# A change to a kernel

A Trainium2 kernel in Tile for eight cores. Each change is traced through the code before it is run; then its result is given, and at the end why.

## The inputs

From the reference program:

~~~python
kernel_name = 'mk_flamingo_gated_d1_seqx_r8_34ac9a'
~~~

The reference program's inputs, by name, type and shape, before any split over the cores:

~~~text
x: bfloat16 [16, 128, 256]
ctx_2048: bfloat16 [16, 128, 256]
g_xattn: bfloat16 [1]
g_ffn: bfloat16 [1]
L0_xattn_ssm_kernel: bfloat16 [16, 256]
L0_xattn_D: bfloat16 [16]
L0_ffn_w_norm: bfloat16 [256]
L0_ffn_w_router: bfloat16 [256, 32]
L0_ffn_w_gate: bfloat16 [32, 256, 176]
L0_ffn_w_up: bfloat16 [32, 256, 176]
L0_ffn_w_down: bfloat16 [32, 176, 256]
L0_ffn_sw_gate: bfloat16 [256, 704]
L0_ffn_sw_up: bfloat16 [256, 704]
L0_ffn_sw_down: bfloat16 [704, 256]
L0_ffn_w_shared_gate: bfloat16 [256, 1]
~~~

## The kernel

This version passes the check below.

~~~python
from concourse import mybir, bass
from concourse.masks import make_identity
BF = mybir.dt.bfloat16
F32 = mybir.dt.float32
F16 = mybir.dt.float16
U16 = mybir.dt.uint16
U8 = mybir.dt.uint8
I32 = mybir.dt.int32
ALU = mybir.AluOpType
ACT = mybir.ActivationFunctionType
ALL = ("core_a", "core_b", "hbm")
FT = [(0, 128), (128, 128), (256, 128), (384, 128), (512, 128), (640, 64)]
def bc(a, dim, n):
    shp = list(a.shape)
    shp[dim] = n
    return a.broadcast_to(shp)
def input_shard_spec():
    return {
        "x": (None, ALL, None),
        "ctx_2048": (None, ALL, None),
        "L0_xattn_ssm_kernel": (ALL, None),
        "L0_xattn_D": (ALL,),
        "L0_ffn_w_gate": (ALL, None, None),
        "L0_ffn_w_up": (ALL, None, None),
        "L0_ffn_w_down": (ALL, None, None),
    }
def kernel(tc, ins, outs):
    nc = tc.nc
    out = outs[0]
    G = [list(range(8))]
    pid = nc.partition_id()
    def kernel(sb, cp, psum_mm, psum_tr, psum_acc, every, mall, yall, fin):
        v, s, g, te, sy = nc.vector, nc.scalar, nc.gpsimd, nc.tensor, nc.sync
        def T(shape, dt=BF, name=None, pool=sb):
            return pool.tile(shape, dt, name=name)
        def mm(name="mm"):
            return psum_mm.tile([128, 512], F32, name=name, tag="mm")
        def tr(shape, dt, name="tr"):
            return psum_tr.tile(shape, dt, name=name, tag="tr")
        def acc(name="acc"):
            return psum_acc.tile([128, 512], F32, name=name, tag="acc")
        rows = lambda a, t: a[:, :, :].rearrange("b r l -> (b r) l")[t * 128:(t + 1) * 128, :]
        rows2 = lambda a: a[:, :, :].rearrange("b r l -> (b r) l").rearrange("(t p) l -> p t l", t=2)
        kp = nc.dram_tensor("kp", [2, 384], BF)
        ka = kp.ap()
        ctx_sb = T([128, 2, 256], name="ctx_sb")
        x_sb = T([128, 2, 256], name="x_sb")
        wz = T([128, 512], name="wz")
        Dsb = T([128, 2], name="Dsb")
        gg = T([128, 2], name="gg")
        Tk = T([128, 2, 256], name="Tk")
        wr = T([128, 2, 33], name="wr")
        wn = T([128, 2], name="wn")
        swg = T([128, 2, 704], name="swg")
        swu = T([128, 2, 704], name="swu")
        swd = T([128, 6, 256], name="swd")
        wg = T([128, 4, 2, 176], name="wg")
        wu = T([128, 4, 2, 176], name="wu")
        wd = T([88, 4, 2, 256], name="wd")
        dum = T([128, 2], F32, name="dum")
        sy.dma_start(out=ctx_sb[:], in_=rows2(ins["ctx_2048"]))
        s.dma_start(out=ka[:, 128:384], in_=ins["L0_xattn_ssm_kernel"][:, :])
        zer = T([2, 128], name="zer")
        v.memset(zer[:], 0.0)
        sy.dma_start(out=x_sb[:], in_=rows2(ins["x"]))
        sy.dma_start(out=ka[:, 0:128], in_=zer[:])
        sy.dma_start(out=Dsb[:], in_=bc(ins["L0_xattn_D"][:].unsqueeze(0), 0, 128))
        sy.dma_start(out=gg[:, 0:1], in_=bc(ins["g_xattn"][:].unsqueeze(0), 0, 128))
        sy.dma_start(out=gg[:, 1:2], in_=bc(ins["g_ffn"][:].unsqueeze(0), 0, 128))
        sy.dma_start(out=Tk[:], in_=bass.AP(tensor=ka.tensor, offset=ka.offset + 1, ap=[[1, 128], [384, 2], [1, 256]]))
        sy.dma_start(out=wr[:, :, 0:32], in_=ins["L0_ffn_w_router"][:, :].rearrange("(k p) e -> p k e", k=2))
        sy.dma_start(out=wr[:, :, 32:33], in_=ins["L0_ffn_w_shared_gate"][:, :].rearrange("(k p) e -> p k e", k=2))
        sy.dma_start(out=wn[:], in_=ins["L0_ffn_w_norm"][:].rearrange("(k p) -> p k", k=2))
        sy.dma_start(out=swg[:], in_=ins["L0_ffn_sw_gate"][:, :].rearrange("(k p) f -> p k f", k=2))
        sy.dma_start(out=swu[:], in_=ins["L0_ffn_sw_up"][:, :].rearrange("(k p) f -> p k f", k=2))
        sd = ins["L0_ffn_sw_down"]
        sy.dma_start(out=swd[:, 0:5, :], in_=sd[0:640, :].rearrange("(k p) d -> p k d", k=5))
        sy.dma_start(out=swd[0:64, 5, :], in_=sd[640:704, :])
        sy.dma_start(out=wg[:], in_=ins["L0_ffn_w_gate"][:, :, :].rearrange("e (k p) f -> p e k f", k=2))
        sy.dma_start(out=wu[:], in_=ins["L0_ffn_w_up"][:, :, :].rearrange("e (k p) f -> p e k f", k=2))
        sy.dma_start(out=wd[:], in_=ins["L0_ffn_w_down"][:, :, :].rearrange("e (k p) d -> p e k d", k=2))
        v.memset(dum[:], 0.0)
        v.memset(wz[:], 0.0)
        s.activation(dum[:], dum[:], ACT.Tanh)
        ident = T([128, 128], name="ident")
        make_identity(nc, ident[:])
        id32 = T([128, 128], F32, name="id32")
        id16 = T([128, 128], F16, name="id16")
        mhalf = T([128, 2], F32, name="mhalf")
        ones = T([128, 128], name="ones")
        TR = T([128, 128], name="TR")
        Z = T([128, 240], name="Z")
        anti = T([128, 128], name="anti")
        av32 = T([128, 128], F32, name="av32")
        sel = lambda o, i, pat, base, cm: g.affine_select(out=o, in_=i, pattern=pat, compare_op=ALU.is_ge, fill=0.0, base=base, channel_multiplier=cm)
        v.memset(ones[:], 1.0)
        v.memset(av32[:], 1.0 / 256)
        v.memset(anti[:], 0.0)
        v.memset(mhalf[:], -0.5)
        v.tensor_copy(id32[:], ident[:])
        v.tensor_copy(id16[:], ident[:])
        g.affine_select(out=anti[:], in_=anti[:], compare_op=ALU.not_equal, fill=1.0, base=-127, pattern=[[1, 128]], channel_multiplier=1)
        iota16 = T([128, 128, 20], name="iota16")
        g.iota(iota16[:], pattern=[[1, 128], [0, 20]], base=1, channel_multiplier=0, allow_small_or_imprecise_dtypes=True)
        iop = T([128, 1], F32, name="iop")
        g.iota(iop[:], pattern=[[0, 1]], base=1, channel_multiplier=1, allow_small_or_imprecise_dtypes=True)
        rst = T([128, 4, 16], name="rst")
        v.memset(rst[:], 1.0)
        v.memset(rst[:, :, 0:1], 0.0)
        v.memset(Z[:, 0:112], 0.0)
        v.memset(Z[:, 128:240], 1.0)
        def warm(n):
            w = mm("wps")
            for i in range(n):
                te.matmul(w[:], wz[:, 0:128], wz[:], start=True, stop=True)
        warm(4)
        tg = T([128, 2], F32, name="tg")
        crev = T([128, 2, 256], name="crev")
        ca = T([128, 2, 256], name="ca")
        cb = T([128, 2, 256], name="cb")
        kab = [[T([128, 2, 16, 16], name=f"k{w}_{t}") for t in range(2)] for w in range(3)]
        kT2, ka2, kb2 = kab
        for t in range(2):
            c0 = ctx_sb[:, t, 127:128]
            rv = bass.AP(tensor=c0.tensor, offset=c0.offset, ap=[list(c0.ap[0]), [128, 2], [-1, 128]])
            v.tensor_copy(crev[:, t].rearrange("p (a c) -> p a c", a=2), rv)
        v.tensor_scalar(ca[:].bitcast(U16), crev[:].bitcast(U16), 0xFFE0, None, ALU.bitwise_and)
        v.tensor_tensor(cb[:], crev[:], ca[:], ALU.subtract)
        for n, (t, w) in enumerate(((0, 0), (0, 1), (0, 2), (1, 0), (1, 2), (1, 1))):
            pool_, tag_ = ((psum_tr, "tr"), (psum_tr, "tr"), (psum_acc, "acc"), (psum_acc, "acc"), (psum_mm, "mm"), (psum_mm, "mm"))[n]
            pk = pool_.tile([128, 256], BF, name="kT", tag=tag_)
            for lb in range(2):
                te.transpose(pk[:, lb * 128:(lb + 1) * 128], (crev, ca, cb)[w][:, t, lb * 128:(lb + 1) * 128], ident[:])
            src = bc(pk[:].rearrange("p (b j) -> p b j", j=8).unsqueeze(2), 2, 2)
            s.activation(kab[w][t][:].rearrange("p l b (u j) -> p (l b) u j", u=2), src, ACT.Copy, scale=0.25)
            if n == 2:
                s.activation(tg[:], gg[:], ACT.Tanh)
        warm(9)
        st = T([128, 2, 6], F32, name="st")
        mv = T([128, 2, 2], F32, name="mv")
        rt = T([128, 2], F32, name="rt")
        AD = T([128, 2, 128], F16, name="AD")
        for t in range(2):
            v.bn_stats(st[:, t, :], x_sb[:, t, :])
        for t in range(2):
            v.bn_aggr(mv[:, t, :], st[:, t, :])
        v.tensor_scalar(rt[:], mv[:, :, 1], 1e-5, None, ALU.add)
        g.tensor_scalar(AD[:, 0, :], anti[:], Dsb[:, 0:1], None, ALU.mult)
        g.tensor_tensor(rt[:], rt[:], mhalf[:], ALU.pow)
        g.tensor_scalar(AD[:, 1, :], anti[:], Dsb[:, 1:2], None, ALU.mult)
        kv = [[[T([128, 16, 8, 8], F16, name=f"kv{t}{lb}{w}") for w in range(2)] for lb in range(2)] for t in range(2)]
        def mkkv(eng, t, lb, w):
            in0 = bc(kT2[t][:, lb, :, 0:8].unsqueeze(2), 2, 8)
            b0 = (ka2, kb2)[w][t][:, lb, :, 0:8]
            in1 = bass.AP(tensor=b0.tensor, offset=b0.offset, ap=[list(b0.ap[0]), [16, 16], [1, 8], [1, 8]])
            eng.tensor_tensor(kv[t][lb][w][:], in0, in1, ALU.mult)
        TA = T([128, 2, 128], F16, name="TA")
        q = [T([128, 256], F32, name=f"q{t}") for t in range(2)]
        qT2 = [T([128, 2, 16, 16], F32, name=f"qT2_{t}") for t in range(2)]
        pq = [None, None]
        def mkq(t):
            s.activation(q[t][:], x_sb[:, t, :], ACT.Identity, scale=rt[:, t:t + 1], bias=qb[:, t:t + 1])
            pq[t] = tr([128, 256], F32, "qT")
            for lb in range(2):
                te.transpose(pq[t][:, lb * 128:(lb + 1) * 128], q[t][:, lb * 128:(lb + 1) * 128], id32[:])
            src = bc(pq[t][:].rearrange("p (b j) -> p b j", j=8).unsqueeze(2), 2, 2)
            s.copy(qT2[t][:].rearrange("p l b (u j) -> p (l b) u j", u=2), src)
        qb = T([128, 2], F32, name="qb")
        wnf = T([128, 2], F32, name="wnf")
        mkkv(v, 0, 0, 0)
        mkkv(v, 0, 0, 1)
        v.tensor_scalar(rt[:], rt[:], tg[:, 0:1], 16.0, ALU.mult, ALU.mult)
        v.scalar_tensor_tensor(qb[:], mv[:, :, 0], -1.0, rt[:], ALU.mult, ALU.mult)
        v.tensor_tensor(TA[:], Tk[:, :, 0:128], AD[:], ALU.add)
        mkq(0)
        mkkv(g, 1, 0, 1)
        mkkv(g, 1, 1, 1)
        mkkv(v, 0, 1, 0)
        mkkv(v, 0, 1, 1)
        mkkv(v, 1, 0, 0)
        v.tensor_scalar(wnf[:], wn[:], (1 + 1e-6) ** -0.5, None, ALU.mult)
        x1 = [acc(f"x1_{t}") for t in range(2)]
        prod = [[T([128, 8, 128], F32, name=f"prod{t}{lo}") for lo in range(2)] for t in range(2)]
        pad = [[T([128, 4, 128], F32, name=f"pad{t}{lo}") for lo in range(2)] for t in range(2)]
        def conv(t, lo, h):
            C = mm("C")
            kvh = lambda lb, w: kv[t][lb][w][:].rearrange("p (b h) d j -> p b h (d j)", h=2)[:, :, h, :]
            Cv = C[:].rearrange("p (b c) -> p b c", b=8)
            terms = [(TA[:, h, :], lo, w) for w in range(2)]
            if lo == 1:
                terms = [(Tk[:, h, 128:256], 0, w) for w in range(2)] + terms
            for i, (st_, lb, w) in enumerate(terms):
                te.matmul(Cv, st_, kvh(lb, w), start=(i == 0), stop=(i == len(terms) - 1))
            b0 = qT2[t][:, lo, h, 0:8]
            qv = bass.AP(tensor=b0.tensor, offset=b0.offset, ap=[list(b0.ap[0]), [32, 8], [1, 8], [1, 8]])
            pv = prod[t][lo][:].rearrange("p d (b h j) -> p b h d j", b=8, h=2)[:, :, h]
            v.tensor_tensor(pv, C[:].rearrange("p (b d j) -> p b d j", b=8, d=8), qv, ALU.mult)
        def fold(eng, t, lo, h):
            hv = lambda a: a.rearrange("p d (b h j) -> p d b h j", b=8, h=2)[:, :, :, h]
            eng.tensor_tensor(hv(pad[t][lo][:]), hv(prod[t][lo][:, 0:4]), hv(prod[t][lo][:, 4:8]), ALU.add)
        def fold2(eng, t, lo):
            eng.tensor_tensor(pad[t][lo][:, 0:2], pad[t][lo][:, 0:2], pad[t][lo][:, 2:4], ALU.add)
        def dsum(t, lo):
            if lo == 0:
                te.matmul(x1[t][:, 0:256], ident[:], x_sb[:, t, :], start=True, stop=False)
            nd = 4 if (t, lo) == (0, 1) else 2
            for d in range(nd):
                te.matmul(x1[t][:, lo * 128:(lo + 1) * 128], pad[t][lo][:, d, :], id32[:], start=False, stop=(d == nd - 1 and lo == 1))
        wr32 = T([128, 2, 33], F32, name="wr32")
        wrc = T([128, 2, 33], F32, name="wrc")
        conv(0, 0, 0)
        fold(g, 0, 0, 0)
        conv(0, 0, 1)
        fold(g, 0, 0, 1)
        fold2(g, 0, 0)
        mkq(1)
        for k in range(2):
            s.activation(wr32[:, k, :], wr[:, k, :], ACT.Copy, scale=wnf[:, k:k + 1])
        mkkv(v, 1, 1, 0)
        conv(0, 1, 0)
        fold(g, 0, 1, 0)
        conv(0, 1, 1)
        fold(g, 0, 1, 1)
        conv(1, 0, 0)
        fold(g, 1, 0, 0)
        conv(1, 0, 1)
        fold(g, 1, 0, 1)
        fold2(g, 1, 0)
        wm = tr([128, 512], F32, "wm")
        for k in range(2):
            te.matmul(wm[:, 0:33], av32[:], wr32[:, k, :], start=(k == 0), stop=(k == 1))
        conv(1, 1, 0)
        conv(1, 1, 1)
        fold(v, 1, 1, 0)
        fold(v, 1, 1, 1)
        fold2(v, 1, 1)
        dsum(0, 0)
        dsum(0, 1)
        v.tensor_tensor(wrc[:], wr32[:], bc(wm[:, 0:33].unsqueeze(1), 1, 2), ALU.subtract)
        sel(TR[:], ones[:], [[1, 128]], 0, -1)
        v.tensor_copy(Z[:, 112:128], TR[:, bass.ds(pid * 16, 16)])
        x1s = [T([128, 256], F32, name=f"x1s{t}") for t in range(2)]
        xT = [T([128, 256], F32, name=f"xT{t}") for t in range(2)]
        lg = [None, None]
        st2 = T([128, 2, 6], F32, name="st2")
        mv2 = T([128, 2, 2], F32, name="mv2")
        rr = [T([128, 1], F32, name=f"rr{t}") for t in range(2)]
        xh = [T([128, 256], F16, name=f"xh{t}") for t in range(2)]
        m8 = [T([128, 8], F32, name=f"m8_{t}") for t in range(2)]
        nm = [T([128, 1], F32, name=f"nm{t}") for t in range(2)]
        mask = [T([128, 32], name=f"mask{t}") for t in range(2)]
        rp = T([128, 2, 32], F32, name="rp")
        lgs = [T([128, 33], F32, name=f"lgs{t}") for t in range(2)]
        def xtrans(t):
            s.copy(x1s[t][:], x1[t][:, 0:256])
            pt = tr([128, 256], F32, "xT")
            for k in range(2):
                te.transpose(pt[:, k * 128:(k + 1) * 128], x1s[t][:, k * 128:(k + 1) * 128], id32[:])
            s.copy(xT[t][:], pt[:])
        def logits(t):
            lg[t] = tr([128, 512], F32, "lg")
            for k in range(2):
                te.matmul(lg[t][:, 0:33], xT[t][:, k * 128:(k + 1) * 128], wrc[:, k, :], start=(k == 0), stop=(k == 1))
        def stats(t):
            v.bn_stats(st2[:, t, :], x1[t][:, 0:256])
            v.bn_aggr(mv2[:, t, :], st2[:, t, :])
            v.tensor_scalar(rr[t][:], mv2[:, t, 1:2], 1e-11 / (1 + 1e-6), None, ALU.add)
            g.tensor_tensor(rr[t][:], rr[t][:], mhalf[:, 0:1], ALU.pow)
        def bcast(dst, src, sem):
            inc = cp.remote_dma_broadcast_einops(dst[:], src[:], remote_sem=cp.sems[sem], repeat="R (b r) l -> S (R r) b l", sizes={"b": 8, "r": 16})
            cp.wait_inc(cp.sems[sem], inc, acquire=[dst[:]])
        def topk(t):
            l32 = lg[t][:, 0:32]
            v.max(m8[t][:], l32)
            v.memset(m8[t][:, 4:8], 3.0e38)
            v.match_replace(rp[:, t, :], m8[t][:], l32, 3.2e38)
            v.tensor_scalar(mask[t][:], rp[:, t, :], 3.1e38, None, ALU.is_ge)
        def norm(t):
            v.tensor_scalar(xh[t][:], x1s[t][:], mv2[:, t, 0:1], rr[t][:, 0:1], ALU.subtract, ALU.mult)
        ex = T([128, 2, 32], F32, name="ex")
        es = T([128, 2], F32, name="es")
        gs = T([128, 2], F32, name="gs")
        px = [None, None]
        xnT = [T([128, 2, 128], F16, name=f"xnT{t}") for t in range(2)]
        def expo(t):
            v.tensor_copy(lgs[t][:], lg[t][:, 0:33])
            v.tensor_scalar(nm[t][:], m8[t][:, 0:1], rr[t][:, 0:1], -1.0, ALU.mult, ALU.mult)
            s.activation(ex[:, t, :], lgs[t][:, 0:32], ACT.Exp, scale=rr[t][:, 0:1], bias=nm[t][:, 0:1], accum_out=es[:, t:t + 1])
        def xntr(t):
            px[t] = psum_acc.tile([128, 2, 128], F16, name="xnTp", tag="acc")
            for k in range(2):
                te.transpose(px[t][:, k, :], xh[t][:, k * 128:(k + 1) * 128], id16[:])
        hs = [[T([128, 2, 128], name=f"hs{t}{fp}") for fp in range(3)] for t in range(2)]
        gu = {}
        def up(t, fp):
            gu[t, fp] = G_ = mm("gu")
            for i in range(2):
                f0, fs = FT[fp * 2 + i]
                for w, wt_ in enumerate((swg, swu)):
                    o = (w * 2 + i) * 128
                    for k in range(2):
                        te.matmul(G_[0:fs, o:o + 128], wt_[:, k, f0:f0 + fs], xnT[t][:, k, :], start=(k == 0), stop=(k == 1))
        def act(t, fp):
            G_ = gu[t, fp]
            sg = sb.tile([128, 256], BF, name="sg", tag="sg", bufs=3)
            hv = hs[t][fp][:].rearrange("p i c -> p (i c)")
            for r0, r1, c1 in ([(0, 128, 256)] if fp < 2 else [(0, 64, 256), (64, 128, 128)]):
                s.activation(sg[r0:r1, 0:c1], G_[r0:r1, 0:c1], ACT.Silu)
            for r0, r1, c1 in ([(0, 128, 256)] if fp < 2 else [(0, 64, 256), (64, 128, 128)]):
                v.tensor_tensor(hv[r0:r1, 0:c1], G_[r0:r1, 256:256 + c1], sg[r0:r1, 0:c1], ALU.mult)
        xtrans(0)
        stats(0)
        dsum(1, 0)
        dsum(1, 1)
        logits(0)
        xtrans(1)
        stats(1)
        topk(0)
        norm(0)
        warm(2)
        logits(1)
        warm(2)
        xntr(0)
        for k in range(2):
            s.activation(xnT[0][:, k, :], px[0][:, k, :], ACT.Copy, scale=wnf[:, k:k + 1])
        topk(1)
        bcast(mall[0], mask[0], 0)
        bcast(mall[1], mask[1], 1)
        bcast(every[0], xh[0], 2)
        warm(2)
        up(0, 0)
        norm(1)
        bcast(every[1], xh[1], 3)
        xntr(1)
        expo(0)
        expo(1)
        for k in range(2):
            s.activation(xnT[1][:, k, :], px[1][:, k, :], ACT.Copy, scale=wnf[:, k:k + 1])
        s.activation(dum[:], dum[:], ACT.Silu)
        M2 = T([128, 4, 16], name="M2")
        I2 = T([128, 4, 16], name="I2")
        for t in range(2):
            v.tensor_copy(M2[:, :, t * 8:(t + 1) * 8], mall[t][:, :, bass.ds(pid * 4, 4)].rearrange("p b e -> p e b"))
        fl = lambda a: a[:].rearrange("p a b -> p (a b)")
        v.tensor_tensor_scan(fl(I2), fl(rst), fl(M2), 0.0, ALU.mult, ALU.add)
        pw = T([128, 2, 4, 8, 2], name="pw")
        pp = tr([128, 512], F32, "pp")
        pos = pp[:, 0:64].rearrange("p (e b) -> p e b", b=16)
        te.matmul(pos, TR[:], M2[:], start=True, stop=False)
        te.matmul(pos[:, :, 1:16], ones[:], I2[:, :, 0:15], start=False, stop=True)
        posx = T([128, 16, 4], name="posx")
        v.scalar_tensor_tensor(posx[:].rearrange("p b e -> p e b"), pos, 200.0, M2[:], ALU.min, ALU.mult)
        po = tr([128, 512], F32, "po")
        for t in range(2):
            for b in range(8):
                te.matmul(po[:, t * 32:t * 32 + 32], Z[:, 112 - 16 * b:240 - 16 * b], mall[t][:, b, :], start=(t == 0 and b == 0), stop=False)
        for b in range(8):
            te.matmul(po[:, 32:64], ones[:], mall[0][:, b, :], start=False, stop=(b == 7))
        Pt = {}
        xe_ps = [None, None]
        xeT = [T([128, 2, 2, 128], F16, name=f"xeT{ep}") for ep in range(2)]
        def mkP(ep, b0, b1):
            Pt[ep, b0] = P = T([128, 128, b1 - b0, 2], name=f"P{ep}_{b0}")
            in0 = bc(posx[:, b0:b1, ep * 2:ep * 2 + 2].unsqueeze(1), 1, 128)
            v.tensor_tensor(P[:], in0, iota16[:].rearrange("p s (a e) -> p s a e", e=2)[:, :, 0:b1 - b0, :], ALU.is_equal)
            for b in range(b0, b1):
                Pt[ep, b] = P[:, :, b - b0, :]
        def gather(ep, b0, b1):
            if b0 == 0:
                xe_ps[ep] = mm(f"xe{ep}")
            for b in range(b0, b1):
                for k in range(2):
                    te.matmul(xe_ps[ep][:, k * 256:(k + 1) * 256].rearrange("p (s e) -> p s e", e=2), every[b // 8][:, b % 8, k * 128:(k + 1) * 128], Pt[ep, b], start=(b == 0 and k == 0), stop=(b == 9 and k == 1))
        def rest(ep):
            with tc.If(need[ep] > 0):
                mkP(ep, 10, 13)
                gather(ep, 10, 13)
            with tc.If(need[ep] > 1):
                mkP(ep, 13, 16)
                gather(ep, 13, 16)
            gather(ep, 9, 10)
        def xevac(ep):
            s.activation(xeT[ep][:, 0], xe_ps[ep][:, 0:256].rearrange("p (s e) -> p e s", e=2), ACT.Copy, scale=wnf[:, 0:1])
            v.tensor_scalar(xeT[ep][:, 1], xe_ps[ep][:, 256:512].rearrange("p (s e) -> p e s", e=2), wnf[:, 1:2], None, ALU.mult)
        re_ = lambda a: a.rearrange("p (R e) -> p R e", e=4)
        v.reciprocal(es[:], es[:])
        for t in range(2):
            v.tensor_scalar(pw[:, 1, :, :, t].rearrange("p e R -> p R e"), ex[:, t, :].rearrange("p (R e) -> p R e", e=4), es[:, t:t + 1], tg[:, 1:2], ALU.mult, ALU.mult)
        for t in range(2):
            v.scalar_tensor_tensor(pw[:, 0, :, :, t].rearrange("p e R -> p R e"), re_(po[:, t * 32:t * 32 + 32]), 200.0, re_(mask[t][:]), ALU.min, ALU.mult)
        few = T([128, 2, 2], F32, name="few")
        cnt = T([128, 2], I32, name="cnt")
        v.tensor_reduce(few[96:128], pp[96:128, 0:64].rearrange("p (a e b) -> p a b e", a=2, e=2)[:, :, 9:13:3, :], axis=mybir.AxisListType.X, op=ALU.min)
        v.tensor_scalar(few[96:128], few[96:128], 128.0, None, ALU.is_lt)
        v.tensor_tensor(cnt[96:128, :], few[96:128, :, 0], few[96:128, :, 1], ALU.add)
        up(0, 1)
        pT_ps = tr([128, 128], BF, "pT")
        te.transpose(pT_ps[:], pw[:].rearrange("p i e R t -> p (i e R t)"), ident[:])
        pT8 = T([64, 128], U8, name="pT8")
        wT = T([128, 128], name="wT")
        s.copy(pT8[:], pT_ps[0:64, :])
        s.copy(wT[64:128, :], pT_ps[64:128, :])
        pd = nc.dram_tensor("pd", [64, 128], U8)
        wdr = nc.dram_tensor("wdr", [64, 128], BF)
        pda, wda = pd.ap(), wdr.ap()
        sy.dma_start(out=pda[:, :], in_=pT8[:])
        s.dma_start(out=wda[:, :], in_=wT[64:128, :])
        pB, wB = [None] * 4, [None] * 4
        def rowload(dst, a, e):
            w = dst is wB
            dst[e] = sb.tile([128, 8, 2, 128], BF if w else U8, name="wB" if w else "pB", tag="wB" if w else "pB", bufs=3)
            sy.dma_start(out=dst[e][:].rearrange("p R t k -> p (R t k)"), in_=bass.AP(tensor=a.tensor, offset=a.offset + e * 2048, ap=[[0, 128], [1, 2048]]))
        for dst, a, e in ((pB, pda, 0), (pB, pda, 3), (wB, wda, 0), (wB, wda, 3), (pB, pda, 1), (wB, wda, 1)):
            rowload(dst, a, e)
        mkP(0, 0, 10)
        need = [nc.values_load(cnt[127:128, i:i + 1], engines=[mybir.EngineType.PE, mybir.EngineType.DVE]) for i in range(2)]
        up(0, 2)
        act(0, 0)
        gather(0, 0, 9)
        rest(0)
        act(0, 1)
        mkP(1, 0, 10)
        xevac(0)
        up(1, 0)
        act(0, 2)
        r1 = T([128, 2], F32, name="r1")
        b1 = T([128, 2], F32, name="b1")
        b2 = T([128, 2], F32, name="b2")
        gl = T([128, 2], F32, name="gl")
        base = [T([128, 256], F32, name=f"base{t}") for t in range(2)]
        g.tensor_scalar(r1[:], mv2[:, :, 1], 1e-5, None, ALU.add)
        g.tensor_tensor(r1[:], r1[:], mhalf[:], ALU.pow)
        g.tensor_scalar(b1[:], r1[:], tg[:, 1:2], None, ALU.mult)
        g.tensor_tensor(b2[:], b1[:], mv2[:, :, 0], ALU.mult)
        g.tensor_scalar(b2[:], b2[:], -1.0, None, ALU.mult)
        g.tensor_scalar(b1[:], b1[:], 1.0, None, ALU.add)
        for t in range(2):
            g.tensor_scalar(gl[:, t:t + 1], lgs[t][:, 32:33], rr[t][:, 0:1], None, ALU.mult)
        s.activation(gs[:], gl[:], ACT.Tanh, scale=0.5)
        g.tensor_scalar(gs[:], gs[:], 0.5, 0.5, ALU.mult, ALU.add)
        g.tensor_scalar(gs[:], gs[:], tg[:, 1:2], None, ALU.mult)
        y = [T([128, 256], name=f"y{e}") for e in range(4)]
        incy = [None] * 4
        gue = [None] * 4
        he = [None] * 4
        shp = [acc(f"shp{t}") for t in range(2)]
        def sdown(t):
            for fi, (f0, fs) in enumerate(FT):
                te.matmul(shp[t][:, 0:256], hs[t][fi // 2][0:fs, fi % 2, :], swd[0:fs, fi, :], start=(fi == 0), stop=(fi == 5))
        def addbase(t):
            v.scalar_tensor_tensor(base[t][:], shp[t][:, 0:256], gs[:, t:t + 1], base[t][:], ALU.mult, ALU.add)
        def eup(e):
            gue[e] = mm("gue")
            for w, wt_ in enumerate((wg, wu)):
                for ft in range(2):
                    for k in range(2):
                        o = (w * 2 + ft) * 128
                        te.matmul(gue[e][0:88, o:o + 128], wt_[:, e, k, ft * 88:(ft + 1) * 88], xeT[e // 2][:, k, e % 2, :], start=(k == 0), stop=(k == 1))
        def eact(e):
            sge = sb.tile([88, 256], BF, name="sge", tag="sge", bufs=2)
            he[e] = sb.tile([88, 256], BF, name="he", tag="he", bufs=2)
            s.activation(sge[:], gue[e][0:88, 0:256], ACT.Silu)
            v.tensor_tensor(he[e][:], gue[e][0:88, 256:512], sge[:], ALU.mult)
        def edown(e):
            yp = mm("yp")
            for ft in range(2):
                te.matmul(yp[:, 0:256], he[e][:, ft * 128:(ft + 1) * 128], wd[:, e, ft, :], start=(ft == 0), stop=(ft == 1))
            s.copy(y[e][:], yp[:, 0:256])
            incy[e] = cp.remote_dma_broadcast_einops(yall[e][:], y[e][:], remote_sem=cp.sems[4 + e], repeat="R p f -> S p R f")
            cp.wait_inc(cp.sems[4 + e], incy[e], acquire=[yall[e][:]])
        PT = [T([128, 8, 2, 128], name=f"PT{e}") for e in range(4)]
        def mkPT(e, part=0):
            if e < 3:
                v.scalar_tensor_tensor(PT[e][:], pB[e][:], iop[:, 0:1], wB[e][:], ALU.is_equal, ALU.mult)
            elif part == 0:
                g.tensor_scalar(PT[e][:], pB[e][:], iop[:, 0:1], None, ALU.is_equal)
            else:
                g.tensor_tensor(PT[e][:], PT[e][:], wB[e][:], ALU.mult)
        def combine(e, t):
            for R in range(8):
                te.matmul(op[t][:, 0:256], PT[e][:, R, t, :], yall[e][:, R, :], start=(e == 0 and R == 0), stop=(e == 3 and R == 7))
        def finish(t):
            res = T([128, 256], name=f"res{t}")
            v.tensor_tensor(res[:], op[t][:, 0:256], base[t][:], ALU.add)
            incf = cp.remote_dma_broadcast_einops(fin[t][:], res[:], remote_sem=cp.sems[8 + t], repeat="R (b r) l -> S (R r) b l", sizes={"b": 8, "r": 16})
            cp.wait_inc(cp.sems[8 + t], incf, acquire=[fin[t][:]])
            sy.dma_start(out=out[t * 8:(t + 1) * 8, :, :].rearrange("b p l -> p b l"), in_=fin[t][:])
        eup(0)
        eact(0)
        gather(1, 0, 9)
        eup(1)
        eact(1)
        rest(1)
        mkPT(3, 0)
        edown(0)
        edown(1)
        mkPT(3, 1)
        xevac(1)
        act(1, 0)
        up(1, 1)
        eup(2)
        eact(2)
        eup(3)
        eact(3)
        mkPT(0)
        rowload(pB, pda, 2)
        rowload(wB, wda, 2)
        sdown(0)
        edown(2)
        edown(3)
        up(1, 2)
        act(1, 1)
        act(1, 2)
        mkPT(1)
        for t in range(2):
            s.activation(base[t][:], x1s[t][:], ACT.Identity, scale=b1[:, t:t + 1], bias=b2[:, t:t + 1])
        sdown(1)
        mkPT(2)
        addbase(0)
        addbase(1)
        op = [tr([128, 512], F32, f"op{t}") for t in range(2)]
        combine(0, 0)
        combine(0, 1)
        combine(1, 0)
        combine(1, 1)
        combine(2, 0)
        combine(3, 0)
        finish(0)
        combine(2, 1)
        combine(3, 1)
        finish(1)
    with tc.sbuf_pool(name="sb", bufs=1) as sb, tc.psum_pool(name="pmm", bufs=4) as psum_mm, tc.psum_pool(name="ptr", bufs=2) as psum_tr, tc.psum_pool(name="pacc", bufs=2) as psum_acc:
        every = [sb.tile([128, 8, 256], F16, name=f"every{t}") for t in range(2)]
        mall = [sb.tile([128, 8, 32], BF, name=f"mall{t}") for t in range(2)]
        yall = [sb.tile([128, 8, 256], BF, name=f"yall{e}") for e in range(4)]
        fin = [sb.tile([128, 8, 256], BF, name=f"fin{t}") for t in range(2)]
        with tc.collective(replica_groups=G, shared_outs=[a[:] for a in every + mall + yall + fin], sems=10) as cp:
            with tc.manual_schedule():
                kernel(sb, cp, psum_mm, psum_tr, psum_acc, every, mall, yall, fin)
~~~

## The check

Each version is built for the chip and then run in the instruction-level simulator with its race detector on. The run must end, and the outputs must be finite and agree with the reference within bounds. A version can fail by a data race, a semaphore race, a deadlock, NaN or inf, wrong values, a read of memory that it has not written, or a refusal by the build. The simulator fills memory that was never written with NaN and refuses most reads of bytes that still belong to an earlier tile. Tile gives a tile its slot at its first write; tiles of one tag take their slots in the order in which the code first writes them, while other ready work may be reordered; a deadlock over slots is found when the kernel is built. The race detector takes semaphore waits and drains, with what follows from them, as order. Queue order serves between TensorE's matmuls and transposes, except in the row-tile case below; on another engine it does not order a compute instruction's write after an earlier compute instruction's read, whatever the distance. It also counts as data races, when nothing orders them, two engines on one PSUM bank and 32-partition quadrant, reads included; two matmuls from different row tiles of one tiling mode into one bank and quadrant; and two Pool instructions in which different Q7 cores both read or both write the same 16 partitions, the cores being counted from each operand's start partition. A wait on an engine's compute instruction covers its earlier compute instructions. Most reads of SBUF or PSUM bytes last written under another tensor's name are refused, padding included.

## Change 1, to the kernel above

~~~diff
--- before.py
+++ after.py
@@ -100,8 +100,8 @@
         v.tensor_copy(id32[:], ident[:])
         v.tensor_copy(id16[:], ident[:])
         g.affine_select(out=anti[:], in_=anti[:], compare_op=ALU.not_equal, fill=1.0, base=-127, pattern=[[1, 128]], channel_multiplier=1)
-        iota16 = T([128, 128, 20], name="iota16")
-        g.iota(iota16[:], pattern=[[1, 128], [0, 20]], base=1, channel_multiplier=0, allow_small_or_imprecise_dtypes=True)
+        iota16 = T([128, 128, 14], name="iota16")
+        g.iota(iota16[:], pattern=[[1, 128], [0, 14]], base=1, channel_multiplier=0, allow_small_or_imprecise_dtypes=True)
         iop = T([128, 1], F32, name="iop")
         g.iota(iop[:], pattern=[[0, 1]], base=1, channel_multiplier=1, allow_small_or_imprecise_dtypes=True)
         rst = T([128, 4, 16], name="rst")
@@ -358,7 +358,7 @@
             te.matmul(po[:, 32:64], ones[:], mall[0][:, b, :], start=False, stop=(b == 7))
         Pt = {}
         xe_ps = [None, None]
-        xeT = [T([128, 2, 2, 128], F16, name=f"xeT{ep}") for ep in range(2)]
+        xeT = [[T([128, 2, 128], F16, name=f"xeT{ep}{k}") for k in range(2)] for ep in range(2)]
         def mkP(ep, b0, b1):
             Pt[ep, b0] = P = T([128, 128, b1 - b0, 2], name=f"P{ep}_{b0}")
             in0 = bc(posx[:, b0:b1, ep * 2:ep * 2 + 2].unsqueeze(1), 1, 128)
@@ -370,29 +370,25 @@
                 xe_ps[ep] = mm(f"xe{ep}")
             for b in range(b0, b1):
                 for k in range(2):
-                    te.matmul(xe_ps[ep][:, k * 256:(k + 1) * 256].rearrange("p (s e) -> p s e", e=2), every[b // 8][:, b % 8, k * 128:(k + 1) * 128], Pt[ep, b], start=(b == 0 and k == 0), stop=(b == 9 and k == 1))
-        def rest(ep):
-            with tc.If(need[ep] > 0):
-                mkP(ep, 10, 13)
-                gather(ep, 10, 13)
-            with tc.If(need[ep] > 1):
-                mkP(ep, 13, 16)
-                gather(ep, 13, 16)
-            gather(ep, 9, 10)
+                    te.matmul(xe_ps[ep][:, k * 256:(k + 1) * 256].rearrange("p (s e) -> p s e", e=2), every[b // 8][:, b % 8, k * 128:(k + 1) * 128], Pt[ep, b], start=(b == 0 and k == 0), stop=(b == 12 and k == 1))
+        def rest():
+            with tc.If(need < 128):
+                for ep in range(2):
+                    mkP(ep, 13, 16)
+                for ep in range(2):
+                    gather(ep, 13, 16)
         def xevac(ep):
-            s.activation(xeT[ep][:, 0], xe_ps[ep][:, 0:256].rearrange("p (s e) -> p e s", e=2), ACT.Copy, scale=wnf[:, 0:1])
-            v.tensor_scalar(xeT[ep][:, 1], xe_ps[ep][:, 256:512].rearrange("p (s e) -> p e s", e=2), wnf[:, 1:2], None, ALU.mult)
+            s.activation(xeT[ep][0][:], xe_ps[ep][:, 0:256].rearrange("p (s e) -> p e s", e=2), ACT.Copy, scale=wnf[:, 0:1])
+            v.tensor_scalar(xeT[ep][1][:], xe_ps[ep][:, 256:512].rearrange("p (s e) -> p e s", e=2), wnf[:, 1:2], None, ALU.mult)
         re_ = lambda a: a.rearrange("p (R e) -> p R e", e=4)
         v.reciprocal(es[:], es[:])
         for t in range(2):
             v.tensor_scalar(pw[:, 1, :, :, t].rearrange("p e R -> p R e"), ex[:, t, :].rearrange("p (R e) -> p R e", e=4), es[:, t:t + 1], tg[:, 1:2], ALU.mult, ALU.mult)
         for t in range(2):
             v.scalar_tensor_tensor(pw[:, 0, :, :, t].rearrange("p e R -> p R e"), re_(po[:, t * 32:t * 32 + 32]), 200.0, re_(mask[t][:]), ALU.min, ALU.mult)
-        few = T([128, 2, 2], F32, name="few")
-        cnt = T([128, 2], I32, name="cnt")
-        v.tensor_reduce(few[96:128], pp[96:128, 0:64].rearrange("p (a e b) -> p a b e", a=2, e=2)[:, :, 9:13:3, :], axis=mybir.AxisListType.X, op=ALU.min)
-        v.tensor_scalar(few[96:128], few[96:128], 128.0, None, ALU.is_lt)
-        v.tensor_tensor(cnt[96:128, :], few[96:128, :, 0], few[96:128, :, 1], ALU.add)
+        mkP(0, 0, 4)
+        cnt = T([128, 1], I32, name="cnt")
+        v.tensor_reduce(cnt[96:128, :], pos[96:128, :, 12], axis=mybir.AxisListType.X, op=ALU.min)
         up(0, 1)
         pT_ps = tr([128, 128], BF, "pT")
         te.transpose(pT_ps[:], pw[:].rearrange("p i e R t -> p (i e R t)"), ident[:])
@@ -412,15 +408,20 @@
             sy.dma_start(out=dst[e][:].rearrange("p R t k -> p (R t k)"), in_=bass.AP(tensor=a.tensor, offset=a.offset + e * 2048, ap=[[0, 128], [1, 2048]]))
         for dst, a, e in ((pB, pda, 0), (pB, pda, 3), (wB, wda, 0), (wB, wda, 3), (pB, pda, 1), (wB, wda, 1)):
             rowload(dst, a, e)
-        mkP(0, 0, 10)
-        need = [nc.values_load(cnt[127:128, i:i + 1], engines=[mybir.EngineType.PE, mybir.EngineType.DVE]) for i in range(2)]
+        mkP(0, 4, 9)
+        mkP(0, 9, 13)
+        mkP(1, 0, 1)
         up(0, 2)
+        gather(0, 0, 12)
+        gather(1, 0, 1)
+        need = nc.values_load(cnt[127:128, 0:1], engines=[mybir.EngineType.PE, mybir.EngineType.DVE])
+        rest()
         act(0, 0)
-        gather(0, 0, 9)
-        rest(0)
         act(0, 1)
-        mkP(1, 0, 10)
+        mkP(1, 1, 7)
+        gather(0, 12, 13)
         xevac(0)
+        mkP(1, 7, 13)
         up(1, 0)
         act(0, 2)
         r1 = T([128, 2], F32, name="r1")
@@ -455,7 +456,7 @@
                 for ft in range(2):
                     for k in range(2):
                         o = (w * 2 + ft) * 128
-                        te.matmul(gue[e][0:88, o:o + 128], wt_[:, e, k, ft * 88:(ft + 1) * 88], xeT[e // 2][:, k, e % 2, :], start=(k == 0), stop=(k == 1))
+                        te.matmul(gue[e][0:88, o:o + 128], wt_[:, e, k, ft * 88:(ft + 1) * 88], xeT[e // 2][k][:, e % 2, :], start=(k == 0), stop=(k == 1))
         def eact(e):
             sge = sb.tile([88, 256], BF, name="sge", tag="sge", bufs=2)
             he[e] = sb.tile([88, 256], BF, name="he", tag="he", bufs=2)
@@ -487,10 +488,13 @@
             sy.dma_start(out=out[t * 8:(t + 1) * 8, :, :].rearrange("b p l -> p b l"), in_=fin[t][:])
         eup(0)
         eact(0)
-        gather(1, 0, 9)
+        gather(1, 1, 7)
         eup(1)
         eact(1)
-        rest(1)
+        mkPT(0)
+        rowload(pB, pda, 2)
+        rowload(wB, wda, 2)
+        gather(1, 7, 13)
         mkPT(3, 0)
         edown(0)
         edown(1)
@@ -498,32 +502,29 @@
         xevac(1)
         act(1, 0)
         up(1, 1)
+        mkPT(1)
         eup(2)
         eact(2)
         eup(3)
         eact(3)
-        mkPT(0)
-        rowload(pB, pda, 2)
-        rowload(wB, wda, 2)
         sdown(0)
         edown(2)
         edown(3)
         up(1, 2)
         act(1, 1)
         act(1, 2)
-        mkPT(1)
+        mkPT(2)
         for t in range(2):
             s.activation(base[t][:], x1s[t][:], ACT.Identity, scale=b1[:, t:t + 1], bias=b2[:, t:t + 1])
-        sdown(1)
-        mkPT(2)
         addbase(0)
-        addbase(1)
         op = [tr([128, 512], F32, f"op{t}") for t in range(2)]
         combine(0, 0)
         combine(0, 1)
         combine(1, 0)
+        sdown(1)
+        addbase(1)
+        combine(2, 0)
         combine(1, 1)
-        combine(2, 0)
         combine(3, 0)
         finish(0)
         combine(2, 1)
~~~

### Trace

1. Hunks in order.
- `iota16` shrinks from [128,128,20] to [128,128,14] BF, and the iota pattern follows.
- `xeT[ep]` is split into `xeT{ep}0` and `xeT{ep}1`, each [128,2,128] F16.
- `gather` now stops at b==12. `rest` becomes a single `tc.If(need < 128)` covering both pairs, blocks 13 to 15.
- `xevac` writes the split tiles.
- `few` goes; `cnt` becomes [128,1] I32, written directly by a min reduce of `pos[96:128, :, 12]`. `mkP(0, 0, 4)` precedes it.
- The P builds are re-cut. `gather(0, 0, 12)`, `gather(1, 0, 1)`, the load of `need` and `rest()` now stand before `act(0, 0)`.
- `eup` reads `xeT[e // 2][k]`.
- Tail: `mkPT(0)` and `rowload` of 2 come earlier; `mkPT(1)`, `mkPT(2)`, `sdown(1)`, `addbase(1)` and the combines move.

2. `iota16`. It is read as `"p s (a e) -> p s a e"` with e=2, so a=7, sliced `0:b1 - b0`. The widths used are ep 0: 4, 5, 4, 3, and ep 1: 1, 6, 6, 3. The largest is 6, within 7. The element value is s+1 in every column, so which column is used does not matter.

3. Space. A P block costs 128*2*2 = 512 bytes. Before, each pair had 10+3+3 = 16 blocks; now it has 4+5+4+3 = 16 and 1+6+6+3 = 16. `iota16` falls from 5120 to 3584 bytes and `xeT` is the same in total. SBUF use does not grow.

4. Every P block before its read. Pair 0 blocks 0-3, 4-8 and 9-12 are built before `gather(0, 0, 12)` and `gather(0, 12, 13)`. Pair 1 block 0 precedes `gather(1, 0, 1)`, 1-6 precede `gather(1, 1, 7)`, and 7-12 precede `gather(1, 7, 13)`. Blocks 13-15 are built inside the same If. The names `P{ep}_{b0}` are all distinct, so no bytes are read under another name.

5. The accumulation flags. The first matmul is b=0, k=0 with `start`, which clears the bits of the whole bank. k=1 at b=0 then overwrites columns 256-511, whose bits are clear. For pair 1 the order is 0, 13-15 (if taken), 1-6, 7-12; all of these add. `stop` falls at b=12, k=1, the last matmul for both pairs. The sum is the same.

6. The condition. `TR[p,j]` is 1 for p<=j, and the scan `I2` supplies earlier blocks, so `pos[127,e,12]` is the inclusive count through block 12. If the minimum over the four experts is at least 128, every later token has position above 128 and matches no iota value from 1 to 128. Skipping is then exact; otherwise the If runs.

7. Is the reduce legal? The input is [32,4], fp32 from PSUM, starting at partition 96; the output is [32,1] I32 in SBUF. It is a minimum of small whole numbers, so no accumulation precision is lost. The Trainium skill's page on scalar operands and the accumulator speaks of int32 refusal for accumulator reads, which this is not. An unseen builder check on the output dtype cannot be settled here. Its reader, `cnt[127:128, 0:1]`, is within the written partitions.

8. The `tr` tag, two slots: `pp`, `po`, then `pT_ps`. The last reads of `pp` (`posx` and the reduce) and of `po` (`pw`) all stand ahead of `te.transpose(pT_ps[:]...)`. A slot is free there.

9. The `mm` tag has four slots (`bufs=4`). The last `warm(2)` before `up(0, 0)` has no reader, so its slot comes back once its matmuls end. From there:
- `up(0, 0)` takes slot 1, `up(0, 1)` slot 2, `up(0, 2)` slot 3.
- `gather(0, 0, 12)` opens `xe0`, slot 4.
- `gather(1, 0, 1)` opens `xe1`, a fifth tile.
Which of the four can be released before that fifth write? `gu[0,0]` is read last by `act(0, 0)`, `gu[0,1]` by `act(0, 1)`, `gu[0,2]` by `act(0, 2)` and `xe0` by `xevac(0)`. All four stand after `rest()` in the new text. No slot is free in code order.

10. Compare the old order: `act(0, 0)` stood before `gather(0, 0, 9)`, and `xe1` opened only after `act(0, 0)`, `act(0, 1)`, `xevac(0)` and `act(0, 2)`. At `edown(0)`, `gue` of expert 0 was already free through `eact(0)`. In the old text these `mm` allocations had a free slot in code order; here that no longer holds.

11. Can reordering rescue it? `act(0, 0)` needs only `up(0, 0)`, and its Silu is on ScalarE, where nothing blocks it. Its multiply, `v.tensor_tensor(hv[...], G_[...], sg[...])`, is on VectorE, and between it and the fifth write stands `tc.If(need < 128)`, which holds VectorE work (`mkP(ep, 13, 16)`) and TensorE work (`gather(ep, 13, 16)`). The If is scheduled as one unit, and its `gather(1, 13, 16)` accumulates into `xe1`, so the unit follows `gather(1, 0, 1)`.
If VectorE keeps code order under `tc.manual_schedule()`, the chain closes: `xe1` waits for the multiply, the multiply waits behind the If, and the If waits for `xe1`. If ready work may be lifted over the If, the multiply goes first and the slot comes free. The printed lines do not define `manual_schedule`, though its name points to the written order.

12. Later `mm` tiles, if that place is passed. At `up(1, 0)` the live tiles are `xe1` and `gu[0,2]`, with `xe0` evacuated. At `eup(1)` they are `xe1`, `gu[1,0]` and `gue`, four at most. `edown(0)` takes a slot freed by `eact`. No further shortage appears.

13. The tail. `pB` and `wB` have three slots holding experts 0, 3 and 1; the loads of 2 still follow `mkPT(0)`, which frees one slot of each. `mkPT(2)` follows those loads. `sdown(1)` reads `hs[1]` after `act(1, 2)`, and `addbase(1)` has `base[1]` before it. `op0` receives e=0,1,2,3 and `op1` e=0,1,2,3, in separate banks, with start and stop at the ends. `finish(1)` follows `addbase(1)`. No semaphore index, increment or remote wait changes.

14. Weighing. Values, flags, space and read order hold. The one clear fault is the fifth `mm` tile opened before any of four tiles is released, with an If on the releasing engine in between. With manual scheduling the forecast is a slot deadlock found at the build. The remaining doubt is whether the scheduler may lift `act(0, 0)` above the If; a refusal of the I32 reduce is a smaller chance.

Verdict before the run: it deadlocks (chance of passing: 36 in 100).

### Result

The version deadlocked.

~~~text
concourse.bass_interp.DeadlockException: Deadlock detected!
Tile pB_726 (needed by I-727, InstDMACopy from kernel.py::408) is waiting for a slot of tag 'pB' (without tag= or offset=, a tile's tag is its name) of pool 'sb' (bufs=3); all of that tag's slots are held by pB_556, pB_558, pB_564.
Tile xe1_608 (needed by I-609, InstMatmult from kernel.py::373) is waiting for a slot of tag 'mm' of pool 'pmm' (bufs=4); all of that tag's slots are held by gu_466, gu_539, gu_574, xe0_583.
If the tiles on a line above must be live at the same time, raise bufs= for their tag or give some of them another tag.
Core 0, ins I-610, InstMatmult from kernel.py::373 deadlocked waiting for instruction I-609, InstMatmult from kernel.py::373 to start in instruction I-610
Core 0, ins I-612, InstTensorLoad from kernel.py::417 deadlocked waiting for instruction I-610, InstMatmult from kernel.py::373 to start in instruction I-612
Core 0, ins I-615, BassTileConditionalBlock from kernel.py::375 deadlocked waiting for instruction I-610, InstMatmult from kernel.py::373 to start in instruction I-615
Core 0, ins I-615, BassTileConditionalBlock from kernel.py::375 deadlocked waiting for instruction I-612, InstTensorLoad from kernel.py::417 to start in instruction I-615
Core 0, ins I-615, BassTileConditionalBlock from kernel.py::375 deadlocked waiting for instruction I-609, InstMatmult from kernel.py::373 to start in instruction I-615
Core 0, ins I-634, InstTensorTensor from kernel.py::310 deadlocked waiting for instruction I-615, BassTileConditionalBlock from kernel.py::375 to start in instruction I-634
Core 0, ins I-637, InstTensorTensor from kernel.py::310 deadlocked waiting for instruction I-634, InstTensorTensor from kernel.py::310 to start in instruction I-637
Core 0, ins I-639, InstTensorTensor from kernel.py::365 deadlocked waiting for instruction I-637, InstTensorTensor from kernel.py::310 to start in instruction I-639
[cut]
~~~

## Trying a fix

Steps 9 and 11 found this. xe1_608, written by I-609, is the fifth mm tile; gu_466, gu_539, gu_574 and xe0_583 hold the four slots. Multiply I-634 waits behind If I-615, which waits for I-609. pB_726 is likely stuck behind the same chain through mkPT(0).

~~~diff
--- before.py
+++ after.py
@@ -414,8 +414,8 @@
         up(0, 2)
         gather(0, 0, 12)
+        act(0, 0)
         gather(1, 0, 1)
         need = nc.values_load(cnt[127:128, 0:1], engines=[mybir.EngineType.PE, mybir.EngineType.DVE])
         rest()
-        act(0, 0)
         act(0, 1)
         mkP(1, 1, 7)
~~~

With act(0, 0) ahead of gather(1, 0, 1), gu_466 has its last read before xe1 is written and before the If, so a slot comes free. Later mm tiles stay within four: xe1, gu[1,0] and two gue at eup(1), with eact(0) freeing one for edown(0). pB and wB free a slot at mkPT(0). No space is added. A hidden race or a fault of the I32 reduce remains the smaller risk. Chance of passing: 82 in 100.

The patched version passed the check.

The run confirms that a slot released before `gather(1, 0, 1)` removes the deadlock, and that the `pB` line, only guessed in the try to hang on the same chain, needed no edit of its own; the patched version was not run on a chip. The patch cures the fault. It gives up only the later place of `act(0, 0)`: `xe1` now waits for its multiply. The try counts two `gue` tiles at `eup(1)`, but `eact(0)` stands before it, so in code order one `gue` is live there, and three `mm` tiles in all.

## Why change 1 failed

A tile of a tag cannot be first written while all the tag's slots are held, and tiles of one tag are first written in code order. The read that releases a slot must therefore not be ordered behind work that waits for the new tile. The rule comes from the check's terms and the message. The kernel before the change opened `xe1` only after `act(0, 0)`, `act(0, 1)`, `xevac(0)` and `act(0, 2)`, so slots were released first.

On a chip. The build stops while the instructions are being ordered, so no program exists and nothing reaches a chip.

The trace in hindsight. Step 9 decided it: its count of `mm` tiles against slots holds. Step 11 left open whether `act(0, 0)` could be lifted over the If, because the printed code does not define `manual_schedule`; the message settles that it was not.

Step 6 is loose in saying that every later token has a position above 128. That holds for tokens routed to the expert, while any other token has 0 in `posx`, which matches no iota value either, so skipping is still exact.

Step 7's doubt about the I32 reduce is settled by the patched version, which keeps that reduce and passed. The same version keeps the loads of 2 after `mkPT(0)`, so step 13's slot order holds there too.

To carry over. When a change opens a tile earlier or releases one later, count the live tiles of its tag at each first write in code order. If they already hold all the slots, check that the last use of one of them is not ordered behind work that needs the new tile. Here that work was a conditional block; placing the releasing read ahead of the first write avoids the question.
